# A change to a kernel

A Trainium2 kernel in raw Bass. Each change is traced through the code before it is run; then its result is given, and at the end why.

## The inputs

From the reference program:

~~~python
kernel_name = 'mk_decoder_postln_d1_seqx_r8_4ee709'
~~~

The reference program's inputs, by name, type and shape:

~~~text
x: float32 [2, 256, 128]
ctx_1024: float32 [2, 512, 128]
L0_attn_router_w: float32 [1, 128]
L0_attn_router_b: float32 [1]
L0_attn_wq: float32 [256, 128]
L0_attn_wk: float32 [256, 128]
L0_attn_wv: float32 [256, 128]
L0_xattn_Wq: float32 [16, 128, 8]
L0_xattn_bq: float32 [16, 8]
L0_xattn_Wk: float32 [16, 128, 8]
L0_xattn_bk: float32 [16, 8]
L0_xattn_Wv: float32 [16, 128, 8]
L0_xattn_bv: float32 [16, 8]
L0_xattn_Wo: float32 [128, 128]
L0_xattn_bo: float32 [128]
L0_ffn_Wg_s: float32 [256, 128]
L0_ffn_Wu_s: float32 [256, 128]
L0_ffn_Wd_s: float32 [128, 256]
L0_ffn_Wg: float32 [8, 256, 128]
L0_ffn_Wu: float32 [8, 256, 128]
L0_ffn_Wd: float32 [8, 128, 256]
L0_ffn_Wr: float32 [8, 128]
L0_ffn_rb: float32 [8]
~~~

## The kernel

This version passes the check below. Parts that the changes do not touch are left out, as marked.

~~~python
import numpy as np
import concourse.bass as bass
from concourse import mybir
from contextlib import ExitStack
F32 = mybir.dt.float32
BF16 = mybir.dt.bfloat16
F32R = mybir.dt.float32r
ALU = mybir.AluOpType
ACT = mybir.ActivationFunctionType
AX = mybir.AxisListType
P = 128
B, T, S, D = 2, 256, 512, 128
H, DH = 16, 8
INNER, EXPERTS = 256, 8
FFNS = EXPERTS + 1
TT, SC, IC = T // P, S // P, INNER // P
KEEP = T // 2
EPS = 1e-5
SCALE = 1.0 / float(np.sqrt(DH))
BF16_ONES = float(np.array([0x3F803F80], np.uint32).view(np.float32)[0])
Q_PART = [0, 0, 0, 1, 1, 2]
K_PART = [0, 1, 2, 0, 1, 0]
# ... lines 23 to 54 stand in the diff
        def sb(name, shape, dt=F32):
            return ctx.enter_context(nc.sbuf_tensor(name, shape, dt))
        def sem(name):
            return ctx.enter_context(nc.semaphore(name))
        x_sb = sb("x_sb", [P, B * TT, D])
# ... lines 60 to 62 left out
        ctx_sb = sb("ctx_sb", [P, B * S])
        wqb_sb, wkb_sb = sb("wqb_sb", [P, P + 1]), sb("wkb_sb", [P, P + 1])
        wq_sb, bq_sb, wk_sb, bk_sb = wqb_sb[:, 0:P], wqb_sb[:, P:P + 1], wkb_sb[:, 0:P], wkb_sb[:, P:P + 1]
        wv_sb = sb("wv_sb", [P, H * DH])
# ... lines 67 to 70 left out
        wg_sb = sb("wg_sb", [P, FFNS, INNER])
        wu_sb = sb("wu_sb", [P, FFNS, INNER])
        wd_sb = sb("wd_sb", [P, FFNS, IC, D])
        wg_hi, wg_lo, wu_hi, wu_lo = (sb(n, [P, FFNS, INNER], F32R) for n in ("wg_hi", "wg_lo", "wu_hi", "wu_lo"))
        ident = sb("ident", [P, P])
        ident_b = sb("ident_b", [P, P], BF16)
        earlier = sb("earlier", [P, TT, T])
        earlier8 = sb("earlier8", [P, TT, EXPERTS, EXPERTS])
        all_one = sb("all_one", [P, T])
        pick = sb("pick", [P, 2, 2, P])
# ... lines 81 to 84 left out
        rw_wide = sb("rw_wide", [P, B * TT, P])
# ... lines 86 to 89 left out
        pre_ln = sb("pre_ln", [P, B * TT, D])
        x1 = sb("x1", [P, B * TT, D])
        x1_bo = sb("x1_bo", [P, B * TT, D])
        x1t = sb("x1t", [P, B, T])
        k_part = sb("k_part", [P, B, 3, S], BF16)
        k_rest = sb("k_rest", [P, B, S])
        q_part = sb("q_part", [P, B, 3, T], BF16)
        q_rest = sb("q_rest", [P, B, T])
        k_pack = sb("k_pack", [PACK, B, H, S], BF16)
        q_pack = sb("q_pack", [PACK, B, H, T], BF16)
        v_aug = sb("v_aug", [P, B, SC, H, 32])
        neg_max = sb("neg_max", [P, B * GROUPS, TT, GROUPS])
        max_rest = sb("max_rest", [P, TT, GROUPS])
        max_part = sb("max_part", [P, 2, TT, 3, GROUPS], BF16)
        max_t = sb("max_t", [3 * GROUPS, 2, T], BF16)
        probs = sb("probs", [P, 3, GROUPS, T])
        junk = probs[:, :, :, :].rearrange("p s j t -> p (s j) t")
        o_sb = sb("o_sb", [P, 2, T])
        inv_den = sb("inv_den", [P, T])
        ht = sb("ht", [P, T])
        x2 = sb("x2", [P, B * TT, D])
        x2t = sb("x2t", [P, B, T])
        x2t_hi, x2t_lo = sb("x2t_hi", [P, B, T], F32R), sb("x2t_lo", [P, B, T], F32R)
        logits = sb("logits", [P, TT, EXPERTS])
# ... lines 114 to 121 left out
        silu = sb("silu", [P, 2, IC * T])
        scaled = sb("scaled", [P, 2, TT * D])
        hidden = sb("hidden", [P, 2, IC, T])
        out_sb = x1
        ring = [ctx.enter_context(nc.psum_tensor(f"ring{i}", [P, 2, 512], F32)) for i in range(2)]
        e_bank = [ctx.enter_context(nc.psum_tensor(f"e_bank{i}", [P, 512], F32)) for i in range(2)]
        o_bank, y_bank = (ctx.enter_context(nc.psum_tensor(n, [P, 512], F32)) for n in ("o_bank", "y_bank"))
        g_bank, u_bank = ring[1][:, 0, :], ring[1][:, 1, :]
        ld = {n: sem("ld_" + n) for n in ("row", "x0", "x1", "flip0", "flip1", "ctx0", "ctx1", "wk", "wv", "wq", "wo",
                                          "bias", "wg", "wu", "wd")}
        consts = sem("consts")
        pads = sem("pads")
        v_blank = sem("v_blank")
# ... lines 135 to 140 stand in the diff
        v_ready = sem("v_ready")
# ... lines 142 to 148 stand in the diff
        w_hi, w_lo = sem("w_hi"), sem("w_lo")
        g_full, u_full, y_full = sem("g_full"), sem("u_full"), sem("y_full")
        silu_done, hidden_ready, y_free = (sem(n) for n in ("silu_done", "hidden_ready", "y_free"))
# ... lines 152 to 159 stand in the diff
        @block.sync
        def _(sp):
            def load(name, dst, src):
                sp.dma_start(dst, src).then_inc(ld[name], 16)
            load("row", row_sb[:, :], row_router.to_broadcast([P, D + 1]))
# ... lines 165 to 169 left out
            def pack_k(b):
                for n, part in sorted(enumerate(K_PART), key=lambda x: x[1]):
                    sp.wait_ge((k1_ready, k2_ready, k3_ready)[part], b + 1)
                    if n == 0:
                        sp.wait_ge(pads, 2 * b + 1)
                    sp.dma_start(k_pack[DH * n:DH * (n + 1), b, :, :], k_part[:, b, part, :]).then_inc(packed[b], 16)
            def pack_q(b):
                for n, part in enumerate(Q_PART):
                    sp.wait_ge((q1_ready, q2_ready, q3_ready)[part], b + 1)
                    if n == 0:
                        sp.wait_ge(q0_pad if b == 0 else pads, 1 if b == 0 else 2)
                    sp.dma_start(q_pack[DH * n:DH * (n + 1), b, :, :], q_part[:, b, part, :]).then_inc(packed[b], 16)
            pack_k(0)
            pack_q(0)
            load("wg", wg_sb[:, :, :], w_gate)
# ... lines 185 to 191 stand in the diff
                    pack_k(1)
                if g == 1:
                    pack_q(1)
                if g == 2:
                    load("wd", wd_sb[:, :, :, :], w_down)
            out_v = out.rearrange("b (t p) d -> p (b t) d", p=P)
            for b in range(B):
                sp.wait_ge(out_ready, b + 1)
                sp.dma_start(out_v[:, TT * b:TT * b + TT, :], out_sb[:, TT * b:TT * b + TT, :]).then_inc(stored, 16)
            sp.wait_ge(stored, 16 * B)
        @block.gpsimd
        def _(pool):
            steps = [0]
            def link(ins):
                steps[0] += 1
                ins.then_inc(pool_step, 1)
                pool.wait_ge(pool_step, steps[0])
            nc.gpsimd.memset(ident[:, :], 0.0)
            nc.gpsimd.memset(earlier[:, :, :], 1.0)
            link(nc.gpsimd.memset(neg_half[:, :], -0.5))
            nc.gpsimd.affine_select(out=ident[:, :], in_=ident[:, :], compare_op=ALU.not_equal, fill=1.0, base=0,
                                    pattern=[[-1, P]], channel_multiplier=1).then_inc(consts, 1)
            nc.gpsimd.affine_select(out=earlier[:, :, :], in_=earlier[:, :, :], compare_op=ALU.is_gt, fill=0.0,
                                    base=0, pattern=[[P, TT], [-1, T]], channel_multiplier=1).then_inc(consts, 1)
            pool.wait_ge(consts, 2)
            nc.gpsimd.memset(k_pack[:, 0, :, :].rearrange("p h s -> p (h s)").bitcast(F32), BF16_ONES).then_inc(pads, 1)
            def power(k, lo, n=TT):
                pool.wait_ge(var_ready, k + 1)
                nc.gpsimd.tensor_tensor(rstd[:, lo:lo + n], var_eps[:, lo:lo + n], neg_half[:, 0:n],
                                        ALU.pow).then_inc(rstd_ready, 1)
            nc.gpsimd.memset(q_pack[:, 1, :, :].rearrange("p h s -> p (h s)").bitcast(F32), 0.0).then_inc(pads, 1)
            power(0, 0)
            nc.gpsimd.tensor_copy(ident_b[:, :], ident[:, :]).then_inc(consts, 1)
            link(nc.gpsimd.memset(v_aug[:, :, :, :, :], 0.0))
            v_heads = v_aug[:, :, :, :, :].rearrange("p b c (h a) w -> p (b c h) a w", a=2)
            for a in range(2):
                nc.gpsimd.memset(v_heads[:, :, a, 16 + DH * a:16 + DH * (a + 1)], 1.0).then_inc(v_blank, 1)
# ... lines 229 to 232 left out
            link(nc.gpsimd.memset(pick[:, :, :, :], 0.0))
            for part in range(2):
                for pair in range(2):
                    v = pick[:, part, pair, :].rearrange("p (j c) -> p j c", j=4)[:, :, 16 * pair:16 * pair + 16]
                    nc.gpsimd.affine_select(out=v, in_=v, compare_op=ALU.not_equal, fill=1.0, base=-16 * part,
# ... lines 238 to 242 left out
            for b in range(B):
                pool.wait_ge(x1_ready, b + 1)
                for t in range(TT * b, TT * b + TT):
                    last = nc.gpsimd.tensor_tensor(x1_bo[:, t, :], x1[:, t, :], bo_sb, ALU.add)
                last.then_inc(x1_bo_ready, 1)
            def split_weights(k):
                pool.wait_ge(w_hi, k + 1)
                w, hi, lo = ((wg_sb, wg_hi, wg_lo), (wu_sb, wu_hi, wu_lo))[k % 2]
                e = slice(3 * (k // 2), 3 * (k // 2) + 3)
                nc.gpsimd.tensor_tensor(lo[:, e, :], w[:, e, :], hi[:, e, :].bitcast(F32), ALU.subtract).then_inc(w_lo, 1)
            def max_parts(g):
# ... lines 254 to 267 stand in the diff
                if g < 3:
                    split_weights(2 * g)
                    split_weights(2 * g + 1)
                if g == 6:
                    power(2, 0)
            for t in range(TT):
# ... lines 274 to 283 stand in the diff
                m = f - b
                pool.wait_ge(scaled_ready, m + 1)
                if m:
# ... lines 287 to 292 stand in the diff
                act.dma_start(dst, src).then_inc(ld[name], 16)
            load("ctx0", ctx_sb[:, 0:S], ctx_t[:, 0:S])
            load("wk", wkb_sb[:, :], wk_bk)
            load("ctx1", ctx_sb[:, S:2 * S], ctx_t[:, S:2 * S])
            load("wv", wv_sb[:, :], wv)
# ... lines 298 to 301 left out
            def k1_of(b):
                act.wait_ge(k_full, b + 1)
                nc.scalar.activation(k_part[:, b, 0, :], (g_bank, u_bank)[b][:, 0:S], ACT.Identity,
                                     bias=bk_sb).then_inc(k1_ready, 1)
            def k2_of(b):
# ... lines 307 to 317 stand in the diff
            k2_of(0)
            q1_of(0)
            q2_of(0)
            k2_of(1)
            def scale_rows(f):
                b, e = divmod(f, FFNS)
                if e == FFNS - 1:
# ... lines 325 to 329 left out
                if e == 0:
                    nc.scalar.copy(scaled[:, m % 2, :], y_bank[:, 0:TT * D]).then_inc(scaled_ready, 1)
                else:
                    if e == 1:
                        act.wait_ge(weights_ready, b + 1)
                    for t in range(TT):
                        last = nc.scalar.activation(scaled[:, m % 2, D * t:D * t + D], y_bank[:, D * t:D * t + D],
                                                    ACT.Copy, scale=weight[:, b, t, e - 1:e])
                    last.then_inc(scaled_ready, 1)
            for n in range(STEPS):
                v = n - PV_LAG - 1
                if 0 <= v < UNITS and v % 8 == 7:
                    act.wait_ge(pv_done, v + 1)
                    nc.scalar.copy(o_sb[:, v // 8 % 2, :], o_bank[:, 0:T]).then_inc(o_moved, 1)
                u = n - E_LAG
                if 0 <= u < UNITS:
                    if u >= 3:
                        act.wait_ge(pv_done, u - 2)
                    for half in range(2):
                        act.wait_ge(e_full, 2 * u + half + 1)
                        nc.scalar.activation(probs[:, u % 3, 2 * half:2 * half + 2, :],
                                             e_bank[half][:, :].rearrange("p (j t) -> p j t", j=2), ACT.Exp,
                                             scale=SCALE).then_inc(exp_done, 1)
# ... lines 353 to 364 stand in the diff
                    e = slice(3 * (k // 2), 3 * (k // 2) + 3)
                    if k < 2:
                        act.wait_ge(ld[name], 16)
                    nc.scalar.copy(hi[:, e, :], w[:, e, :]).then_inc(w_hi, 1)
                if n in EXPERT_AT:
                    f = EXPERT_AT[n]
# ... lines 371 to 375 left out
        def _(dve):
            steps = [0]
            def link(ins):
                steps[0] += 1
                ins.then_inc(dve_step, 1)
# ... lines 381 to 389 stand in the diff
                link(last)
                for t in range(lo, lo + TT):
                    last = nc.vector.bn_aggr(moments[:, t, :], stats[:, t, :])
                link(last)
                nc.vector.tensor_scalar(var_eps[:, lo:lo + TT], moments[:, lo:lo + TT, 1], EPS, None,
                                        ALU.add).then_inc(var_ready, 1)
            def normalize(dst, src, lo, k, signal, value):
                dve.wait_ge(rstd_ready, k + 1)
                for t in range(lo, lo + TT):
                    last = nc.vector.tensor_scalar(dst[:, t, :], src[:, t, :], moments[:, t, 0:1], rstd[:, t:t + 1],
                                                   ALU.subtract, ALU.mult)
                last.then_inc(signal, 1)
            nc.vector.memset(warm[:, :], 0.0).then_inc(ready_to_warm, 1)
            nc.vector.memset(all_one[:, :], 1.0)
            nc.vector.memset(q_pack[:, 0, :, :].rearrange("p h s -> p (h s)").bitcast(F32), 0.0).then_inc(q0_pad, 1)
            def row_weights(b):
                dve.wait_ge(ld[f"x{b}"], 16)
                lo = TT * b
                if b == 0:
                    dve.wait_ge(ld["row"], 16)
                for t in range(lo, lo + TT):
                    last = nc.vector.tensor_tensor_reduce(junk[:, t, 0:D], x_sb[:, t, :], rw_w, 1.0, 0.0, ALU.mult,
                                                          ALU.add, rw_dot[:, t:t + 1])
                link(last)
                link(nc.vector.tensor_scalar(rw[:, lo:lo + TT], rw_dot[:, lo:lo + TT], rw_b, None, ALU.add))
                for t in range(lo, lo + TT):
                    last = nc.vector.tensor_scalar(rw_wide[:, t, :], all_one[:, 0:P], rw[:, t:t + 1], None, ALU.mult)
                last.then_inc(rw_ready, 1)
            def k_rest_of(b):
                dve.wait_ge(k1_ready, b + 1)
                nc.vector.scalar_tensor_tensor(out=k_rest[:, b, :], in0=(g_bank, u_bank)[b][:, 0:S], scalar=bk_sb,
                                               in1=k_part[:, b, 0, :], op0=ALU.add,
                                               op1=ALU.subtract).then_inc(k_rest_ready, 1)
            def k3_of(b):
                dve.wait_ge(k2_ready, b + 1)
# ... lines 425 to 435 stand in the diff
                                        ALU.subtract).then_inc(q3_ready, 1)
            def v_of(b):
                dve.wait_ge(v_full, b + 1)
# ... lines 439 to 445 stand in the diff
                    last = nc.vector.tensor_tensor(dst[:, :, :, a, DH * a:DH * (a + 1)], src[:, :, :, a, :],
                                                   bias[:, :, a, :].unsqueeze(1).to_broadcast([P, SC, H // 2, DH]), ALU.add)
                last.then_inc(v_ready, 1)
            def rank_rows(b):
                lo = TT * b
# ... lines 451 to 457 stand in the diff
                                                   accum_out=above[:, lo + t:lo + t + 1])
                    last = nc.vector.scalar_tensor_tensor(out=junk[:, 2 * (lo + t) + 1, :], in0=rows, scalar=rw[:, lo + t:lo + t + 1],
                                                          in1=earlier[:, t, :], op0=ALU.is_equal, op1=ALU.mult,
                                                          accum_out=ties[:, lo + t:lo + t + 1])
                link(last)
                link(nc.vector.tensor_tensor(rank[:, lo:lo + TT], above[:, lo:lo + TT], ties[:, lo:lo + TT], ALU.add))
                link(nc.vector.tensor_scalar(kept[:, lo:lo + TT], rank[:, lo:lo + TT], KEEP - 0.5, None, ALU.is_lt))
            def residual_1(b):
                dve.wait_ge(ld[f"flip{b}"], 16)
                for t in range(TT * b, TT * b + TT):
                    last = nc.vector.scalar_tensor_tensor(out=pre_ln[:, t, :], in0=flip_sb[:, t, :], scalar=kept[:, t:t + 1],
# ... lines 469 to 476 stand in the diff
            moments_of(pre_ln, 0, 0)
            k_rest_of(0)
            normalize(x1, pre_ln, 0, 0, x1_ready, 1)
            k3_of(0)
            copy_x1t(0)
            row_weights(1)
            k_rest_of(1)
            q_rest_of(0)
            q3_of(0)
            rank_rows(1)
            residual_1(1)
            moments_of(pre_ln, TT, 1)
# ... lines 489 to 520 stand in the diff
                link(nc.vector.tensor_scalar(e_one[:, :, :], e_neg[:, :, :], 1.0, None, ALU.add))
                link(nc.vector.reciprocal(prob[:, :, :], e_one[:, :, :]))
                rival = prob[:, :, :].unsqueeze(2).to_broadcast(shape)
                own = prob[:, :, :].unsqueeze(3).to_broadcast(shape)
                nc.vector.tensor_tensor(beat[:, :, :, :], rival, own, ALU.is_gt)
                link(nc.vector.tensor_tensor(tie8[:, :, :, :], rival, own, ALU.is_equal))
                if b == 0:
                    dve.wait_ge(consts, 8)
                link(nc.vector.tensor_tensor(tie8[:, :, :, :], tie8[:, :, :, :], earlier8[:, :, :, :], ALU.mult))
                link(nc.vector.tensor_tensor(beat[:, :, :, :], beat[:, :, :, :], tie8[:, :, :, :], ALU.add))
                link(nc.vector.tensor_reduce(rank8[:, :, :], beat[:, :, :, :], AX.X, ALU.add))
                link(nc.vector.tensor_scalar(top2[:, :, :], rank8[:, :, :], 1.5, None, ALU.is_lt))
                nc.vector.tensor_tensor(weight[:, b, :, :], prob[:, :, :], top2[:, :, :], ALU.mult).then_inc(weights_ready, 1)
            def finish(b):
                f = FFNS * (b + 1) - 1
# ... lines 536 to 538 left out
                    dve.wait_ge(weights_ready, 1)
                for t in range(TT):
                    last = nc.vector.scalar_tensor_tensor(
                        out=pre_ln[:, TT * b + t, :], in0=y_bank[:, D * t:D * (t + 1)],
                        scalar=weight[:, b, t, EXPERTS - 1:EXPERTS], in1=x2[:, TT * b + t, :], op0=ALU.mult, op1=ALU.add)
# ... lines 544 to 549 stand in the diff
                    dve.wait_ge(ring_full, place[("score", n)] + 1)
                    nc.vector.tensor_reduce(neg_max[:, n // GROUPS, :, n % GROUPS], ring_pair(("score", n))[:, :, :], AX.X,
                                            ALU.max, negate=True).then_inc(ring_free, 1)
                if n in EXPERT_AT:
                    f = EXPERT_AT[n]
                    dve.wait_ge(u_full, f + 1)
                    dve.wait_ge(silu_done, f + 1)
                    if f >= 2:
                        dve.wait_ge(y_full, f - 1)
                    nc.vector.tensor_tensor(hidden[:, f % 2, :, :].rearrange("p c t -> p (c t)"), u_bank[:, :], silu[:, f % 2, :],
                                            ALU.mult).then_inc(hidden_ready, 1)
# ... lines 561 to 578 stand in the diff
                    pe.wait_ge(ld["wk"], 16)
                nc.tensor.matmul((g_bank, u_bank)[b][:, 0:S], wk_sb, ctx_sb[:, S * b:S * b + S],
                                 start=True, stop=True).then_inc(k_full, 1)
            def v_proj(b):
# ... lines 583 to 609 stand in the diff
            spread_rows(0)
            k_proj(0)
            k_proj(1)
            v_proj(0)
            v_proj(1)
            x1T(0)
# ... lines 616 to 632 stand in the diff
                    if u >= 1:
                        pe.wait_ge(exp_done, 2 * (u - 1) + half + 1)
                    for jj in range(2):
                        h = GROUPS * (2 * half + jj) + i
                        last = nc.tensor.matmul(e_bank[half][:, T * jj:T * jj + T], k_pack[:, b, h, P * c:P * c + P],
                                                q_pack[:, b, h, :], start=True, stop=True)
                    last.then_inc(e_full, 1)
# ... lines 640 to 647 stand in the diff
                    last = nc.tensor.matmul(o_bank[32 * j:32 * j + 32, 0:T], v_aug[:, b, c, GROUPS * j + i, :],
                                            probs[:, u % 3, j, :], start=(u % 8 == 0), stop=(u % 8 == 7),
# ... lines 650 to 665 stand in the diff
                    pe.wait_ge(consts, 7)
# ... lines 667 to 692 stand in the diff
                    pe.wait_ge(w_lo, 6)
                    pe.wait_ge(ring_free, place[("score", B * H - 1)] + 1)
                pe.wait_ge(x2t_split, b + 1)
                for hi, lo, dst, full, used in ((wg_hi, wg_lo, g_bank, g_full, silu_done),
                                                (wu_hi, wu_lo, u_bank, u_full, hidden_ready)):
                    if f >= 1:
                        pe.wait_ge(used, f)
                    for c in range(IC):
                        col = slice(P * c, P * c + P)
                        for k, (w, x) in enumerate(((hi, x2t_hi), (hi, x2t_lo), (lo, x2t_hi))):
                            last = nc.tensor.matmul(dst[:, T * c:T * c + T], w[:, e, col], x[:, b, :],
                                                    start=(k == 0), stop=(k == 2))
                    last.then_inc(full, 1)
            def down(f):
                e = f % FFNS
# ... lines 708 to 714 stand in the diff
                    pe.wait_ge(scaled_ready, f - f // FFNS)
                for t in range(TT):
                    for c in range(IC):
                        last = nc.tensor.matmul(y_bank[:, D * t:D * t + D], hidden[:, f % 2, c, P * t:P * t + P],
                                                wd_sb[:, e, c, :], start=(c == 0), stop=(c == IC - 1))
                last.then_inc(y_full, 1)
            for n in range(STEPS):
                if n == 0:
                    pe.wait_ge(packed[0], 16 * 2 * SLOTS)
                if n == H:
# ... lines 725 to 744 stand in the diff
           L0_ffn_Wd_s, L0_ffn_Wg, L0_ffn_Wu, L0_ffn_Wd, L0_ffn_Wr, L0_ffn_rb):
    import concourse.bacc as bacc
    from concourse.bass_utils import run_bass_kernel_spmd
    a = np.asarray
    def rows(v):
        return a(v).reshape(B * TT, P, D).transpose(1, 0, 2)
    def by_width(w):
        return a(w).transpose(1, 2, 0).reshape(D, DH * H)
    up = [np.concatenate([a(s)[None], a(w)]) for s, w in
          ((L0_ffn_Wg_s, L0_ffn_Wg), (L0_ffn_Wu_s, L0_ffn_Wu), (L0_ffn_Wd_s, L0_ffn_Wd))]
    arrays = {
        "x_rows": rows(x),
        "x_flip": rows(a(x)[:, ::-1]),
        "row_router": np.concatenate([a(L0_attn_router_w).reshape(1, D), a(L0_attn_router_b).reshape(1, 1)], 1),
        "ctx_t": a(ctx_1024).reshape(B * S, D).T,
        "wq_bq": np.concatenate([by_width(L0_xattn_Wq), a(L0_xattn_bq).T.reshape(P, 1)], 1),
        "wk_bk": np.concatenate([by_width(L0_xattn_Wk), a(L0_xattn_bk).T.reshape(P, 1)], 1),
        "wv": a(L0_xattn_Wv).transpose(1, 0, 2).reshape(D, H * DH),
        "wo_wr": np.concatenate([a(L0_xattn_Wo), a(L0_ffn_Wr).T], 1),
        "bv_bo_br": np.concatenate([a(L0_xattn_bv).ravel(), a(L0_xattn_bo), a(L0_ffn_rb)])[None],
        "w_gate": up[0].transpose(2, 0, 1),
        "w_up": up[1].transpose(2, 0, 1),
        "w_down": up[2].reshape(FFNS, D, IC, P).transpose(3, 0, 2, 1),
# ... lines 768 to 770 left out
    args = [nc.dram_tensor(n, v.shape, mybir.dt.from_np(v.dtype), kind="ExternalInput").ap() for n, v in arrays.items()]
    args.append(nc.dram_tensor("out_dram", (B, T, D), F32, kind="ExternalOutput").ap())
# ... lines 773 to 775 left out
~~~

## The check

Each version is built for the chip and then run in the instruction-level simulator with its race detector on. The run must end, and the outputs must be finite and agree with the reference within bounds. A version can fail by a data race, a semaphore race, a deadlock, NaN or inf, wrong values, a read of memory that it has not written, or a refusal by the build. The simulator fills memory that was never written with NaN and refuses most reads of bytes that still belong to an earlier tile. The race detector takes semaphore waits and drains, with what follows from them, as order. Queue order serves between TensorE's matmuls and transposes, except in the row-tile case below; on another engine it does not order a compute instruction's write after an earlier compute instruction's read, whatever the distance. It also counts as data races, when nothing orders them, two engines on one PSUM bank and 32-partition quadrant, reads included; two matmuls from different row tiles of one tiling mode into one bank and quadrant; and two Pool instructions in which different Q7 cores both read or both write the same 16 partitions, the cores being counted from each operand's start partition. A wait on an engine's compute instruction covers its earlier compute instructions. Most reads of SBUF or PSUM bytes last written under another tensor's name are refused, padding included.

## Change 1, to the kernel above

~~~diff
--- before.py
+++ after.py
@@ -23,32 +23,34 @@
 SLOTS, MAX_ROW, PACK = len(Q_PART), 64, 96
 GROUPS = 4
 UNITS = B * GROUPS * SC
-ROUTE_AT = (37, 50)
 E_LAG, PV_LAG = 8, 9
 MAX_LAG = 1
+LATE = ((27, 30, 32, 35), (UNITS + PV_LAG, UNITS + PV_LAG + 2, UNITS + PV_LAG + 4, UNITS + PV_LAG + 5))
+ROUTE_AT = (39, UNITS + PV_LAG + 8)
 def plan():
     extras, experts = {1: [("x1T", 1)], 3: [("q", 1)]}, {}
-    for b, late in ((0, (2, 4, 6, 8)), (1, (1, 3, 5, 6))):
-        done = GROUPS * SC * (b + 1) + PV_LAG
-        for n, kind in zip(late, ("num_den", "attn_out", "x2T", "logits")):
-            extras.setdefault(done + n, []).append((kind, b))
+    for g in range(B * GROUPS):
+        extras.setdefault(GROUPS * (g + 1) + MAX_LAG, []).append(("max_rows", g))
+    for b in range(B):
+        for n, kind in zip(LATE[b], ("num_den", "attn_out", "x2T", "logits")):
+            extras.setdefault(n, []).append((kind, b))
     first = UNITS + PV_LAG
     for f in range(B * FFNS):
         experts[first + f] = f
     return extras, experts, first + B * FFNS
 EXTRAS, EXPERT_AT, STEPS = plan()
-MAX_ROWS_AT = {GROUPS * (g + 1) + MAX_LAG: g for g in range(B * GROUPS)}
-def ring_places():
-    order = [("x1T", 0), ("q", 0)]
+def bank_orders():
+    ring, side = [], [("x1T", 0), ("q", 0)]
     for n in range(STEPS):
-        order += ([("score", n)] if n < B * H else []) + EXTRAS.get(n, [])
-    last_score = order.index(("score", B * H - 1))
+        ring += [("score", n)] if n < B * H else []
+        for item in EXTRAS.get(n, []):
+            (ring if item[0] == "num_den" else side).append(item)
     places, user = {}, [0, 0]
-    for k, item in enumerate(order):
-        pair = 0 if k < 2 or k > last_score else k % 2
+    for k, item in enumerate(ring):
+        pair = k % 2 if item != ("num_den", 1) else 0
         places[item] = (k, pair, user[pair])
         user[pair] = k + 1
-    return places
+    return places, {item: k for k, item in enumerate(side)}
 def decoder_layer(nc, x_rows, x_flip, row_router, ctx_t, wq_bq, wk_bk, wv, wo_wr, bv_bo_br, w_gate, w_up, w_down, out):
     ctx = ExitStack()
     with ctx:
@@ -135,6 +137,7 @@
         q0_pad = sem("q0_pad")
         rw_ready, rw_rows, ready_to_warm = sem("rw_ready"), sem("rw_rows"), sem("ready_to_warm")
         ring_full, ring_free = sem("ring_full"), sem("ring_free")
+        side_full, side_free = sem("side_full"), sem("side_free")
         k_full, v_full = sem("k_full"), sem("v_full")
         k1_ready, k_rest_ready, k2_ready, k3_ready = (sem(n) for n in ("k1", "k_rest_r", "k2", "k3"))
         q1_ready, q2_ready, q3_ready = (sem(n) for n in ("q1", "q2", "q3"))
@@ -142,7 +145,7 @@
         var_ready, rstd_ready = sem("var_ready"), sem("rstd_ready")
         x1_ready, x1_bo_ready = sem("x1_ready"), sem("x1_bo_ready")
         packed = [sem(f"packed{b}") for b in range(B)]
-        parts_ready, rows_full, max_t_ready = sem("parts_ready"), sem("rows_full"), sem("max_t_ready")
+        parts_ready = sem("parts_ready")
         max_in = [sem(f"max_in{g}") for g in range(B * GROUPS)]
         e_full, exp_done, pv_done, o_moved = sem("e_full"), sem("exp_done"), sem("pv_done"), sem("o_moved")
         x2_ready, x2t_split, e_neg_ready = sem("x2_ready"), sem("x2t_split"), sem("e_neg_ready")
@@ -152,8 +155,10 @@
         scaled_ready, added, weights_ready = sem("scaled_ready"), sem("added"), sem("weights_ready")
         out_ready, stored = sem("out_ready"), sem("stored")
         dve_step, pool_step = sem("dve_step"), sem("pool_step")
-        places = ring_places()
+        places, side_place = bank_orders()
         place = {item: k for item, (k, _, _) in places.items()}
+        def side_bank(item):
+            return ring[0][:, 1, :] if item[0] in ("attn_out", "x2T", "logits") and item[1] == 1 else y_bank
         def ring_pair(item):
             return ring[places[item][1]]
         block = ctx.enter_context(nc.Block())
@@ -185,7 +190,7 @@
             load("wu", wu_sb[:, :, :], w_up)
             for g in range(B * GROUPS):
                 b, i = divmod(g, GROUPS)
-                sp.wait_ge(max_t_ready, g + 1)
+                sp.wait_ge(side_free, side_place[("max_rows", g)] + 1)
                 sp.dma_start(q_pack[MAX_ROW:MAX_ROW + 3, b, i:H:GROUPS, :],
                              max_t[:, g % 2, :]).then_inc(max_in[g], 16)
                 if g == 0:
@@ -254,14 +259,14 @@
                 part = max_part[:, g % 2, :, :, :]
                 pool.wait_ge(ring_free, place[("score", GROUPS * (g + 1) - 1)] + 1)
                 if g >= 2:
-                    pool.wait_ge(rows_full, g - 1)
+                    pool.wait_ge(side_full, side_place[("max_rows", g - 2)] + 1)
                 link(nc.gpsimd.tensor_copy(part[:, :, 0, :], neg_max[:, g, :, :]))
                 link(nc.gpsimd.tensor_tensor(max_rest[:, :, :], neg_max[:, g, :, :], part[:, :, 0, :], ALU.subtract))
                 link(nc.gpsimd.tensor_copy(part[:, :, 1, :], max_rest[:, :, :]))
                 nc.gpsimd.tensor_tensor(part[:, :, 2, :], max_rest[:, :, :], part[:, :, 1, :],
                                         ALU.subtract).then_inc(parts_ready, 1)
             def exp_logits(b, t):
-                pool.wait_ge(ring_free, place[("logits", b)] + 1)
+                pool.wait_ge(side_free, side_place[("logits", b)] + 1)
                 nc.gpsimd.tensor_tensor(e_neg[:, t, :], inv_e[:, t, :], logits[:, t, :], ALU.pow).then_inc(e_neg_ready, 1)
             for g in range(B * GROUPS):
                 max_parts(g)
@@ -274,10 +279,8 @@
                 exp_logits(0, t)
             for f in range(B * FFNS):
                 b, e = divmod(f, FFNS)
-                if f == 3:
+                if f == 2:
                     power(3, TT)
-                if f in (7, 8):
-                    exp_logits(1, f - 7)
                 if e == FFNS - 1:
                     power(2 + B + b, TT * b)
                     continue
@@ -287,6 +290,8 @@
                     pool.wait_ge(added, m)
                 x2_b = x2[:, TT * b:TT * b + TT, :].rearrange("p t d -> p (t d)")
                 nc.gpsimd.tensor_tensor(x2_b, x2_b, scaled[:, m % 2, :], ALU.add).then_inc(added, 1)
+                if f in (5, 6):
+                    exp_logits(1, f - 5)
         @block.scalar
         def _(act):
             def load(name, dst, src):
@@ -307,11 +312,11 @@
                 act.wait_ge(k_rest_ready, b + 1)
                 nc.scalar.copy(k_part[:, b, 1, :], k_rest[:, b, :]).then_inc(k2_ready, 1)
             def q1_of(b):
-                act.wait_ge(ring_full, place[("q", b)] + 1)
-                nc.scalar.activation(q_part[:, b, 0, :], ring_pair(("q", b))[:, 0, 0:T], ACT.Identity,
+                act.wait_ge(side_full, side_place[("q", b)] + 1)
+                nc.scalar.activation(q_part[:, b, 0, :], side_bank(("q", b))[:, 0:T], ACT.Identity,
                                      bias=bq_sb).then_inc(q1_ready, 1)
             def q2_of(b):
-                act.wait_ge(ring_free, place[("q", b)] + 1)
+                act.wait_ge(side_free, side_place[("q", b)] + 1)
                 nc.scalar.copy(q_part[:, b, 1, :], q_rest[:, b, :]).then_inc(q2_ready, 1)
             k1_of(0)
             k1_of(1)
@@ -353,12 +358,13 @@
                 if ("q", 1) in EXTRAS.get(n, []):
                     q1_of(1)
                     q2_of(1)
-                if n in MAX_ROWS_AT:
-                    g = MAX_ROWS_AT[n]
-                    act.wait_ge(rows_full, g + 1)
-                    if g >= 2:
-                        act.wait_ge(max_in[g - 2], 16)
-                    nc.scalar.copy(max_t[:, g % 2, :], y_bank[0:3 * GROUPS, 0:T // 2].bitcast(BF16)).then_inc(max_t_ready, 1)
+                for kind, k in EXTRAS.get(n, []):
+                    if kind == "max_rows":
+                        act.wait_ge(side_full, side_place[("max_rows", k)] + 1)
+                        if k >= 2:
+                            act.wait_ge(max_in[k - 2], 16)
+                        nc.scalar.copy(max_t[:, k % 2, :],
+                                       y_bank[0:3 * GROUPS, 0:T // 2].bitcast(BF16)).then_inc(side_free, 1)
                 if 4 <= n < 10:
                     k = n - 4
                     w, hi, name = ((wg_sb, wg_hi, "wg"), (wu_sb, wu_hi, "wu"))[k % 2]
@@ -381,9 +387,12 @@
                 dve.wait_ge(dve_step, steps[0])
             def from_ring(item):
                 dve.wait_ge(ring_full, place[item] + 1)
-                return ring_pair(item)[:, 0, :]
+                return ring_pair(item)
+            def from_side(item):
+                dve.wait_ge(side_full, side_place[item] + 1)
+                return side_bank(item)
             def emptied(item):
-                dve.wait_ge(ring_free, place[item] + 1)
+                dve.wait_ge(side_free, side_place[item] + 1)
             def moments_of(src, lo, k):
                 for t in range(lo, lo + TT):
                     last = nc.vector.bn_stats(stats[:, t, :], src[:, t, :])
@@ -425,11 +434,11 @@
                 nc.vector.tensor_tensor(k_part[:, b, 2, :], k_rest[:, b, :], k_part[:, b, 1, :],
                                         ALU.subtract).then_inc(k3_ready, 1)
             def q_rest_of(b):
-                rows = from_ring(("q", b))
+                rows = from_side(("q", b))
                 dve.wait_ge(q1_ready, b + 1)
                 nc.vector.scalar_tensor_tensor(out=q_rest[:, b, :], in0=rows[:, 0:T], scalar=bq_sb,
                                                in1=q_part[:, b, 0, :], op0=ALU.add,
-                                               op1=ALU.subtract).then_inc(ring_free, 1)
+                                               op1=ALU.subtract).then_inc(side_free, 1)
             def q3_of(b):
                 dve.wait_ge(q2_ready, b + 1)
                 nc.vector.tensor_tensor(q_part[:, b, 2, :], q_rest[:, b, :], q_part[:, b, 1, :],
@@ -439,7 +448,7 @@
                 if b == 0:
                     dve.wait_ge(ld["bias"], 16)
                     dve.wait_ge(v_blank, 2)
-                src = (y_bank, o_bank)[b][:, :].rearrange("p (c h a k) -> p c h a k", c=SC, a=2, k=DH)
+                src = (o_bank, e_bank[1])[b][:, :].rearrange("p (c h a k) -> p c h a k", c=SC, a=2, k=DH)
                 dst = v_aug[:, b, :, :, :].rearrange("p c (h a) w -> p c h a w", a=2)
                 bias = bv_sb.rearrange("p (h a k) -> p h a k", a=2, k=DH)
                 for a in range(2):
@@ -451,7 +460,7 @@
                 if b == 0:
                     dve.wait_ge(consts, 2)
                 dve.wait_ge(rw_rows, b + 1)
-                rows = e_bank[b][:, 0:T]
+                rows = e_bank[0][:, T * b:T * b + T]
                 for t in range(TT):
                     nc.vector.scalar_tensor_tensor(out=junk[:, 2 * (lo + t), :], in0=rows, scalar=rw[:, lo + t:lo + t + 1],
                                                    in1=all_one[:, :], op0=ALU.is_gt, op1=ALU.mult,
@@ -469,8 +478,8 @@
                                                           in1=x_sb[:, t, :], op0=ALU.mult, op1=ALU.add)
                 link(last)
             def copy_x1t(b):
-                rows = from_ring(("x1T", b))
-                nc.vector.tensor_copy(x1t[:, b, :], rows[:, 0:T]).then_inc(ring_free, 1)
+                rows = from_side(("x1T", b))
+                nc.vector.tensor_copy(x1t[:, b, :], rows[:, 0:T]).then_inc(side_free, 1)
             row_weights(0)
             rank_rows(0)
             residual_1(0)
@@ -489,32 +498,39 @@
             def x1_of_1():
                 normalize(x1, pre_ln, TT, 1, x1_ready, 2)
             chores = {0: [x1_of_1], 1: [lambda: k3_of(1)], 2: [lambda: v_of(0)], 4: [lambda: q3_of(1)], 6: [lambda: v_of(1)],
-                      ROUTE_AT[0]: [lambda: route(0)], ROUTE_AT[1]: [lambda: route(1)]}
+                      ROUTE_AT[0]: [lambda: route(0)], ROUTE_AT[1]: [lambda: route(1)],
+                      LATE[0][0] + 1: [lambda: divide(0)], LATE[1][0] + 1: [lambda: divide(1)],
+                      LATE[0][1] + 1: [lambda: x2_of(0)], LATE[1][1] + 1: [lambda: x2_of(1)],
+                      UNITS + PV_LAG + FFNS + 1: [lambda: out_of(0)]}
             def num_den(b):
                 rows = from_ring(("num_den", b))
-                link(nc.vector.reciprocal(inv_den[:, :], rows[:, T:2 * T]))
-                nc.vector.tensor_tensor(ht[:, :], rows[:, 0:T], inv_den[:, :], ALU.mult).then_inc(ring_free, 1)
+                nc.vector.reciprocal(inv_den[:, 0:T // 2], rows[:, 1, 0:T // 2])
+            def divide(b):
+                rows = ring_pair(("num_den", b))
+                link(nc.vector.reciprocal(inv_den[:, T // 2:], rows[:, 1, T // 2:T]))
+                nc.vector.tensor_tensor(ht[:, :], rows[:, 0, 0:T], inv_den[:, :], ALU.mult).then_inc(ring_free, 1)
             def attn_out(b):
-                rows = from_ring(("attn_out", b))
+                rows = from_side(("attn_out", b))
                 lo = TT * b
                 dve.wait_ge(x1_bo_ready, b + 1)
                 nc.vector.tensor_tensor(pre_ln[:, lo:lo + TT, :], rows[:, 0:T].rearrange("p (t d) -> p t d", t=TT),
-                                        x1_bo[:, lo:lo + TT, :], ALU.add).then_inc(ring_free, 1)
+                                        x1_bo[:, lo:lo + TT, :], ALU.add).then_inc(side_free, 1)
                 emptied(("attn_out", b))
                 moments_of(pre_ln, lo, 2 + b)
-                normalize(x2, pre_ln, lo, 2 + b, x2_ready, b + 1)
+            def x2_of(b):
+                normalize(x2, pre_ln, TT * b, 2 + b, x2_ready, b + 1)
             def x2T(b):
-                rows = from_ring(("x2T", b))
+                rows = from_side(("x2T", b))
                 nc.vector.tensor_copy(x2t_hi[:, b, :], rows[:, 0:T])
-                nc.vector.tensor_copy(x2t[:, b, :], rows[:, 0:T]).then_inc(ring_free, 1)
+                nc.vector.tensor_copy(x2t[:, b, :], rows[:, 0:T]).then_inc(side_free, 1)
                 emptied(("x2T", b))
                 nc.vector.tensor_tensor(x2t_lo[:, b, :], x2t[:, b, :], x2t_hi[:, b, :].bitcast(F32),
                                         ALU.subtract).then_inc(x2t_split, 1)
             def add_router_bias(b):
-                rows = from_ring(("logits", b))
+                rows = from_side(("logits", b))
                 for t in range(TT):
                     last = nc.vector.tensor_tensor(logits[:, t, :], rows[:, EXPERTS * t:EXPERTS * (t + 1)], br_sb[:, :], ALU.add)
-                last.then_inc(ring_free, 1)
+                last.then_inc(side_free, 1)
             def route(b):
                 shape = [P, TT, EXPERTS, EXPERTS]
                 dve.wait_ge(e_neg_ready, TT * (b + 1))
@@ -544,6 +560,7 @@
                 last.then_inc(y_free, 1)
                 dve.wait_ge(y_free, b + 1)
                 moments_of(pre_ln, TT * b, 2 + B + b)
+            def out_of(b):
                 normalize(out_sb, pre_ln, TT * b, 2 + B + b, out_ready, b + 1)
             for n in range(STEPS):
                 if n < B * H:
@@ -561,18 +578,20 @@
                     if f == FFNS:
                         finish(0)
                 for kind, k in EXTRAS.get(n, []):
-                    {"num_den": num_den, "attn_out": attn_out, "x2T": x2T, "logits": add_router_bias,
-                     "x1T": copy_x1t, "q": q_rest_of}[kind](k)
+                    if kind != "max_rows":
+                        {"num_den": num_den, "attn_out": attn_out, "x2T": x2T, "logits": add_router_bias,
+                         "x1T": copy_x1t, "q": q_rest_of}[kind](k)
                 for chore in chores.get(n, []):
                     chore()
             finish(1)
+            out_of(1)
         @block.tensor
         def _(pe):
             def ring_bank(item):
                 _, pair, free = places[item]
                 if free:
                     pe.wait_ge(ring_free, free)
-                return ring[pair][:, 0, :]
+                return ring[pair]
             def k_proj(b):
                 pe.wait_ge(ld[f"ctx{b}"], 16)
                 if b == 0:
@@ -583,27 +602,31 @@
                 if b == 0:
                     pe.wait_ge(ld["wv"], 16)
                 for c in range(SC):
-                    last = nc.tensor.matmul((y_bank, o_bank)[b][:, P * c:P * c + P], ctx_sb[:, S * b + P * c:S * b + P * c + P],
+                    last = nc.tensor.matmul((o_bank, e_bank[1])[b][:, P * c:P * c + P], ctx_sb[:, S * b + P * c:S * b + P * c + P],
                                             wv_sb[:, :], start=True, stop=True)
                 last.then_inc(v_full, 1)
+            def to_side(item):
+                if side_place[item]:
+                    pe.wait_ge(side_free, side_place[item])
+                return side_bank(item)
             def transposed(item, src, ready, value):
-                dst = ring_bank(item)
+                dst = to_side(item)
                 pe.wait_ge(ready, value)
                 for t in range(TT):
                     last = nc.tensor.transpose(dst[:, P * t:P * t + P], src(t), ident[:, :])
-                last.then_inc(ring_full, 1)
+                last.then_inc(side_full, 1)
             def q_proj(b):
-                dst = ring_bank(("q", b))
+                dst = to_side(("q", b))
                 if b == 0:
                     pe.wait_ge(ld["wq"], 16)
-                pe.wait_ge(ring_free, place[("x1T", b)] + 1)
-                nc.tensor.matmul(dst[:, 0:T], wq_sb, x1t[:, b, :], start=True, stop=True).then_inc(ring_full, 1)
+                pe.wait_ge(side_free, side_place[("x1T", b)] + 1)
+                nc.tensor.matmul(dst[:, 0:T], wq_sb, x1t[:, b, :], start=True, stop=True).then_inc(side_full, 1)
             def spread_rows(b):
                 if b == 0:
                     pe.wait_ge(consts, 1)
                 pe.wait_ge(rw_ready, b + 1)
                 for t in range(TT):
-                    last = nc.tensor.transpose(e_bank[b][:, P * t:P * t + P], rw_wide[:, TT * b + t, :], ident[:, :])
+                    last = nc.tensor.transpose(e_bank[0][:, T * b + P * t:T * b + P * t + P], rw_wide[:, TT * b + t, :], ident[:, :])
                 last.then_inc(rw_rows, 1)
             def x1T(b):
                 transposed(("x1T", b), lambda t: x1[:, TT * b + t, :], x1_ready, b + 1)
@@ -616,17 +639,19 @@
             q_proj(0)
             spread_rows(1)
             def scores(n):
-                ring_bank(("score", n))
+                dst = ring_bank(("score", n))
                 if n == 0:
                     pe.wait_ge(k_rest_ready, 2)
                 b, i, j = n // H, n // GROUPS % GROUPS, n % GROUPS
                 h = GROUPS * j + i
                 for t in range(TT):
-                    last = nc.tensor.matmul(ring_pair(("score", n))[:, t, :], q_pack[:, b, h, P * t:P * t + P],
+                    last = nc.tensor.matmul(dst[:, t, :], q_pack[:, b, h, P * t:P * t + P],
                                             k_pack[:, b, h, :], start=True, stop=True)
                 last.then_inc(ring_full, 1)
             def scores_t(u):
                 b, i, c = u // (GROUPS * SC), u // SC % GROUPS, u % SC
+                if u == 0:
+                    pe.wait_ge(v_ready, B)
                 if c == 0:
                     pe.wait_ge(max_in[GROUPS * b + i], 16)
                 for half in range(2):
@@ -640,8 +665,6 @@
             def p_v(u):
                 b, i, c = u // (GROUPS * SC), u // SC % GROUPS, u % SC
                 pe.wait_ge(exp_done, 2 * u + 2)
-                if u == 0:
-                    pe.wait_ge(v_ready, B)
                 if u % 8 == 0 and u:
                     pe.wait_ge(o_moved, u // 8)
                 for j in range(4):
@@ -650,16 +673,14 @@
                                             tile_position=(0, 32 * j))
                 last.then_inc(pv_done, 1)
             def max_rows(g):
+                dst = to_side(("max_rows", g))
                 pe.wait_ge(parts_ready, g + 1)
                 if g == 0:
                     pe.wait_ge(consts, 3)
-                    pe.wait_ge(v_ready, 1)
-                else:
-                    pe.wait_ge(max_t_ready, g)
-                for t in range(TT):
-                    last = nc.tensor.transpose(y_bank[0:3 * GROUPS, 64 * t:64 * t + 64].bitcast(BF16),
+                for t in range(TT):
+                    last = nc.tensor.transpose(dst[0:3 * GROUPS, 64 * t:64 * t + 64].bitcast(BF16),
                                                max_part[:, g % 2, t, :, :].rearrange("p a j -> p (a j)"), ident_b[:, :])
-                last.then_inc(rows_full, 1)
+                last.then_inc(side_full, 1)
             def num_den(b):
                 dst = ring_bank(("num_den", b))
                 if b == 0:
@@ -667,26 +688,26 @@
                 pe.wait_ge(o_moved, 2 * b + 2)
                 for part in range(2):
                     for pair in range(2):
-                        last = nc.tensor.matmul(dst[:, T * part:T * part + T], pick[:, part, pair, :], o_sb[:, pair, :],
+                        last = nc.tensor.matmul(dst[:, part, 0:T], pick[:, part, pair, :], o_sb[:, pair, :],
                                                 start=(pair == 0), stop=(pair == 1))
                 last.then_inc(ring_full, 1)
             def attn_out(b):
-                dst = ring_bank(("attn_out", b))
+                dst = to_side(("attn_out", b))
                 if b == 0:
                     pe.wait_ge(ld["wo"], 16)
                 pe.wait_ge(ring_free, place[("num_den", b)] + 1)
                 for t in range(TT):
                     last = nc.tensor.matmul(dst[:, D * t:D * t + D], ht[:, P * t:P * t + P], wo_sb, start=True, stop=True)
-                last.then_inc(ring_full, 1)
+                last.then_inc(side_full, 1)
             def x2T(b):
                 transposed(("x2T", b), lambda t: x2[:, TT * b + t, :], x2_ready, b + 1)
             def router(b):
-                dst = ring_bank(("logits", b))
-                pe.wait_ge(ring_free, place[("x2T", b)] + 1)
+                dst = to_side(("logits", b))
+                pe.wait_ge(side_free, side_place[("x2T", b)] + 1)
                 for t in range(TT):
                     last = nc.tensor.matmul(dst[:, EXPERTS * t:EXPERTS * (t + 1)], x2t[:, b, P * t:P * t + P], wr_sb,
                                             start=True, stop=True)
-                last.then_inc(ring_full, 1)
+                last.then_inc(side_full, 1)
             def up(f):
                 b, e = divmod(f, FFNS)
                 if f == 0:
@@ -708,7 +729,7 @@
                 pe.wait_ge(hidden_ready, f + 1)
                 if f == 0:
                     pe.wait_ge(ld["wd"], 16)
-                    pe.wait_ge(max_t_ready, B * GROUPS)
+                    pe.wait_ge(side_free, side_place[("attn_out", 1)])
                 elif e == 0:
                     pe.wait_ge(y_free, f // FFNS)
                 else:
@@ -725,20 +746,17 @@
                     pe.wait_ge(packed[1], 16 * 2 * SLOTS)
                 if n < B * H:
                     scores(n)
-                for kind, k in EXTRAS.get(n, []):
-                    {"num_den": num_den, "attn_out": attn_out, "x2T": x2T, "logits": router,
-                     "x1T": x1T, "q": q_proj}[kind](k)
                 if 0 <= n - E_LAG < UNITS:
                     scores_t(n - E_LAG)
                 if 0 <= n - PV_LAG < UNITS:
                     p_v(n - PV_LAG)
-                if n in MAX_ROWS_AT:
-                    max_rows(MAX_ROWS_AT[n])
                 if n in EXPERT_AT:
-                    f = EXPERT_AT[n]
-                    up(f)
-                    if f >= 1:
-                        down(f - 1)
+                    up(EXPERT_AT[n])
+                for kind, k in EXTRAS.get(n, []):
+                    {"max_rows": max_rows, "num_den": num_den, "attn_out": attn_out, "x2T": x2T, "logits": router,
+                     "x1T": x1T, "q": q_proj}[kind](k)
+                if EXPERT_AT.get(n, 0) >= 1:
+                    down(EXPERT_AT[n] - 1)
             down(B * FFNS - 1)
 def kernel(x, ctx_1024, L0_attn_router_w, L0_attn_router_b, L0_attn_wq, L0_attn_wk, L0_attn_wv, L0_xattn_Wq, L0_xattn_bq,
            L0_xattn_Wk, L0_xattn_bk, L0_xattn_Wv, L0_xattn_bv, L0_xattn_Wo, L0_xattn_bo, L0_ffn_Wg_s, L0_ffn_Wu_s,
~~~

### Trace

1. The hunks, in order.
- `plan`: `LATE`, `ROUTE_AT=(39,49)`, and max_rows entered into `EXTRAS`.
- `bank_orders`: `ring` holds scores and num_den; the rest go to `side`.
- Semaphores: adds `side_full`/`side_free`, drops `rows_full`/`max_t_ready`.
- `side_bank`: `y_bank`, or `ring[0][:,1,:]` for the batch 1 tail.
- SP and Pool: waits renamed; `power(3,TT)` at f=2; `exp_logits(1,·)` after f=5 and f=6.
- ACT: q and max_rows on the side semaphores.
- DVE: `from_ring` returns the pair, `from_side` is new; v source is `o_bank`/`e_bank[1]`; rank rows both come from `e_bank[0]`; num_den is split into `num_den`+`divide`, and `x2_of`, `out_of` become separate chores.
- PE: matching targets and waits; `v_ready` moves to `scores_t(0)`; extras come after `up`.

2. Constants. UNITS=32, first=41, STEPS=59. `LATE` is (27,30,32,35) and (41,43,45,46). max_rows falls at 5,9,13,17,21,25,29,33. Side places: x1T0=0, q0=1, x1T1=2, q1=3, mr0..mr5=4..9, mr6=10, attn_out0=11, x2T0=12, mr7=13, logits0=14, attn_out1=15, x2T1=16, logits1=17.

3. Can a side wait be met by the wrong increment, given that ACT and DVE both raise `side_free`? `to_side` waits `side_free >= side_place[item]`, so item k is written only after k frees. The consumer waits `side_full >= k+1`. One item is outstanding at a time, and each consumer increments once: `x1t` copy, `q_rest`, ACT copy, the `attn_out` add, `x2t` copy, last bias add. Strictly serial, so this closes.

4. Rank rows now share `e_bank[0]`. Does `spread_rows(1)` write the bank while DVE reads columns 0..255 in `rank_rows(0)`? On PE it follows `q_proj(0)`, which waits `side_free >= 1`, raised by `copy_x1t(0)`; on DVE that follows `rank_rows(0)`. A wait on an engine's compute instruction covers its earlier compute instructions. Closed.

5. `e_bank[1]` and `o_bank` now hold the v projections. `scores_t(0)` at n=8 waits `v_ready >= 2`; `v_of(0)` and `v_of(1)` are chores at n=2 and n=6, after `rank_rows(1)`. That also covers the `e_bank[0]` reads and `o_bank` before `p_v(0)`. DVE at n=6 needs only scores 0..6 from PE, already issued, so no cycle arises.

6. Ring places. At n=27 `ring` receives score 27 and then num_den 0. Hence score n has k=n up to 27, num_den0 has k=28, score 28 has k=29, score 29 k=30, score 30 k=31, score 31 k=32, num_den1 k=33. Pairs: num_den0 is in pair 0, score 28 in pair 1, score 29 in pair 0, num_den1 forced to pair 0. The waits from `user`: score 28 waits 28, score 29 waits 29, score 30 waits 30, num_den1 waits 33. The first trips: score 0 has no wait, score 1 none, score 2 waits 1; pair 1's former k_proj data is covered by `k_rest_ready >= 2`.

7. PE side: `ring_full` is raised 28 by score 27, 29 by num_den0, 30 by score 28. These match place+1, so the full direction is sound.

8. Does the free direction keep the same order? The scheme counts increments, so DVE must release num_den0 as the 29th and score 28 as the 30th. In the DVE loop, each trip starts with `dve.wait_ge(ring_full, place[("score", n)] + 1)` and `tensor_reduce(neg_max...).then_inc(ring_free, 1)`; then experts, extras and chores.
- n=27: the score 27 reduce raises `ring_free` to 28. `num_den(0)` follows, doing only `nc.vector.reciprocal(inv_den[:, 0:T // 2], rows[:, 1, 0:T // 2])` with no increment.
- n=28: the score 28 reduce waits `ring_full >= 30` and raises `ring_free` to 29. Only at the end of this trip does the chore `LATE[0][0] + 1 = 28` run `divide(0)`, which reads `rows[:, 1, T//2:T]`, then `rows[:, 0, 0:T]`, and raises `ring_free` to 30.
So the 29th increment comes from score 28 and the 30th from num_den0: the two are swapped.

9. What passes on 29? PE at n=29 starts with `scores(29)`: `ring_bank` gives pair 0 with `pe.wait_ge(ring_free, 29)`, meant to say that num_den0 is consumed. It passes on the score 28 reduce, before `divide(0)` has read `ring[0]`. The matmuls then write `dst[:, t, :]`, 512 columns in both banks of `ring[0]`, on all 128 partitions. `divide(0)` reads those same banks.

10. Does another PE wait between close it? PE at n=28: `scores(28)` waits 28; `scores_t(20)` waits `max_in[5]` and `exp_done`; `p_v(19)` waits `exp_done >= 40`. `max_in[5]` stems from `max_rows(5)` at n=25 and Pool's `ring_free >= 24`; `exp_done` stems from ACT, e_full and pv_done. None depends on `divide(0)`. Scores 29 inputs, `q_pack`/`k_pack` of batch 1, were waited for at n=H=16. There is no ordering. The Trainium skill's PSUM page states that a TensorE write and a VectorE read in one bank and quadrant collide without arbitration, so this is also a bank conflict.

11. Is `ht` exposed too? `attn_out(0)` waits `ring_free >= 29`, also too low, but it comes after `scores(30)` on PE, which waited 30, the `divide(0)` increment. That access closes by accident. Pool's `max_parts(6)` waits 28, the true score 27. `max_parts(7)` waits 33, after all swaps.

12. Batch 1: `num_den(1)` waits 33 and `divide(1)` at n=42 raises 34; no score remains, so order holds. `attn_out(1)` waits 34 before writing `ring[0][:,1,:]`. `down(0)` at n=42 waits `side_free >= 15`, the last y_bank side user logits0. `up(0)` waits 33 before g/u banks. Closed.

13. Tail liveness: `power(3,TT)` at Pool f=2 needs `scaled_ready` 2, from `down(1)` at n=43, before `x2_of(1)` at n=44 and `x2T(1)` at n=45. `out_of(0)` lands at n=51, `route(1)` at n=49, with `exp_logits` after f=6 fed by `down(6)` at n=48. No cycle shows.

14. Weighing: all increments of `ring_free` come from one engine in a fixed order, so the wait is not ambiguous but simply one count early. The swapped release leaves `scores(29)` and `divide(0)` unordered on every schedule. The forecast is a reported data race on `ring[0]`, ahead of any comparison of values.

Verdict before the run: it fails with a data race (chance of passing: 4 in 100).

### Result

The version failed with a data race.

~~~text
PsumBankConflict: PSUM bank conflict (core 0): PE WRITE(ring0) and the earlier DVE READ(ring0) both use PSUM bank 1, partitions 0-31, and nothing orders them: the earlier instruction is DVE instruction #92 and engine PE is only synchronized with DVE instructions through #91.
Prior Instruction I-806 : DVE Reciprocal out=[dt.float32@inv_den_set+128:[[256, 128], [1, 128]]] in=[dt.float32@ring0_set+640:[[1024, 128], [1, 128]]]  update:S[dve_step]++1
Current Instruction I-1392 :  PE Matmult out=[dt.float32@ring0_set+512:[[1024, 128], [1, 512]]] in=[dt.bfloat16@k_pack_set+11776:[[16384, 96], [1, 512]], dt.bfloat16@q_pack_set+6016:[[8192, 96], [1, 128]]] start_tensor_calc=True stop_tensor_calc=True tile_size=(128, 128) tile_position=(0, 0)  update:S[ring_full]++1
~~~

## Trying a fix

Steps 8 and 9 found this: read #92, I-806, is `divide(0)`'s reciprocal at `ring0`+640; write I-1392 is `scores(29)`, t=1, synchronized only through #91. A repair must wait for release 30; corrected counts keep the split, and `attn_out(0)` (step 11) needs the same.

~~~diff
--- before.py
+++ after.py
@@ -50,5 +50,5 @@
         pair = k % 2 if item != ("num_den", 1) else 0
         places[item] = (k, pair, user[pair])
-        user[pair] = k + 1
+        user[pair] = k + (2 if item == ("num_den", 0) else 1)
     return places, {item: k for k, item in enumerate(side)}
 def decoder_layer(nc, x_rows, x_flip, row_router, ctx_t, wq_bq, wk_bk, wv, wo_wr, bv_bo_br, w_gate, w_up, w_down, out):
@@ -696,5 +696,5 @@
                 if b == 0:
                     pe.wait_ge(ld["wo"], 16)
-                pe.wait_ge(ring_free, place[("num_den", b)] + 1)
+                pe.wait_ge(ring_free, place[("num_den", b)] + 2 - b)
                 for t in range(TT):
                     last = nc.tensor.matmul(dst[:, D * t:D * t + D], ht[:, P * t:P * t + P], wo_sb, start=True, stop=True)
~~~

`scores(29)` and `attn_out(0)` now wait for 30, raised by the last instruction of `divide(0)`, which covers both reciprocals. `scores(30)` keeps 30, which includes score 28's release at 29; batch 1 keeps 34. DVE reaches `divide(0)` after score 28 alone, so the higher wait makes no cycle. The remaining risk is a second fault in the rearranged tail, hidden so far because the run stopped here. Chance of passing: 85 in 100.

The patched version passed the check.

The patched version passed, which confirms the counts; it was not run on a chip. It cures the fault and keeps the score 28 reduce between the two reciprocals. "A repair must wait for release 30" is too strong: `divide(0)` could instead release before that reduce. "`attn_out(0)` (step 11) needs the same" is false: PE had already waited 30 at `scores(30)`. No run tested that hunk alone.

## Why change 1 failed

When one engine's consumers all release through one counting semaphore, as with `ring_free` here, a wait on it stands for one consumer only if that consumer's release is among the increments that the wait counts. In the first kernel `num_den` read and released within its own trip, so the two orders agreed.

The Trainium skill's PSUM page says a TensorE write against a VectorE read in one bank and quadrant is not arbitrated, with an error and wrong data. A chip is therefore exposed; no run shows how often the two overlap there.

The trace in hindsight. The forecast was right. Steps 6 to 9 decided it, and step 10's finding that no other wait orders the pair is borne out by the message.

Step 5 is false in "needs only scores 0..6 from PE": through n=6 DVE also needs `x1T` 1, `q` 1 and `v_full` 2, all issued by PE before `scores_t(0)` at n=8, so its conclusion of no cycle stands.

The too-low wait of `attn_out(0)` noted in step 11 is raised to 30 in the patched version, the release that `divide(0)` gives. That version also passes with the batch 1 tail of steps 12 and 13 unchanged.

To carry over. When part of a bank's consumer is deferred to a later loop trip and releases go through one counting semaphore, list the increments in the consumer engine's order and compare them with the order the producer's wait values assume.
